# Rescheduling of the edge-count build, the layer-0 scale and gate work, and the last attention group's ELU epilogue across engines

A Trainium2 kernel in raw Bass, reviewed for correctness before it was run.

## The reference

~~~python
import numpy as np
import jax
import jax.numpy as jnp
def _softmax(x, axis=-1):
    return jax.nn.softmax(x, axis=axis)
def _gelu(x):
    return jax.nn.gelu(x, approximate=True)
def _silu(x):
    return jax.nn.silu(x)
def _sigmoid(x):
    return jax.nn.sigmoid(x)
def _layernorm(x, axis=-1, eps=1e-05):
    m = jnp.mean(x, axis=axis, keepdims=True)
    v = jnp.var(x, axis=axis, keepdims=True)
    return (x - m) / jnp.sqrt(v + eps)
def _scatter_add(tgt, idx, src, axis=0):
    return tgt.at[idx].add(src)
def _segment_sum(src, seg, n):
    return jax.ops.segment_sum(src, seg, n)
kernel_name = 'mk_gnn_preln_d4_gnn_r8_f192fe'
def setup_inputs(seed: int=0):
    np.random.seed(seed)
    _w = jnp.asarray
    def _rec_inputs():
        import jax
        import jax.numpy as jnp
        _gk = jax.random.key(seed)
        x = -0.0004776 + 1.001 * jax.random.normal(jax.random.fold_in(_gk, 1), (1250, 1024), jnp.float32)
        src = jax.random.randint(jax.random.fold_in(_gk, 2), (20000,), 0, 1250, jnp.int32)
        dst = jax.random.randint(jax.random.fold_in(_gk, 3), (20000,), 0, 1250, jnp.int32)
        _o = jnp.argsort(dst, stable=True)
        src = src[_o]
        dst = dst[_o]
        edge_weight = -0.000130211 + 0.031236 * jax.random.normal(jax.random.fold_in(_gk, 13), (20000,), jnp.float32)
        return (x, src, dst, edge_weight)
    x, src, dst, edge_weight = _rec_inputs()
    def _L0_gnn_setup():
        import jax, jax.numpy as jnp
        import numpy as np
        N_DIM = 1024
        NHID = 512
        NUM_K = 4
        DIA_LEN = [50] * 60
        N_NODES = sum(DIA_LEN)
        def _build_edge_index(dia_len):
            pieces = []
            off = 0
            for L in dia_len:
                idx = np.arange(off, off + L)
                src = np.repeat(idx, L)
                dst = np.tile(idx, L)
                m = src != dst
                pieces.append(np.stack([src[m], dst[m]], axis=0))
                off += L
            return np.concatenate(pieces, axis=1).astype(np.int32)
        def _graph_gcn(x, row, col, gw, gb, n_nodes):
            deg = jax.ops.segment_sum(jnp.ones(row.shape[0], x.dtype), col, num_segments=n_nodes)
            dis = jnp.maximum(deg, 1.0) ** (-0.5)
            norm = dis[row] * dis[col]
            x_i = x[col]
            x_j = x[row]
            alpha = jnp.tanh(x_i @ gw[:x.shape[1]] + x_j @ gw[x.shape[1]:] + gb)
            msg = norm[:, None] * alpha * x_j
            return jax.ops.segment_sum(msg, col, num_segments=n_nodes)
        key = jax.random.key(seed)
        ks = jax.random.split(key, 6)
        emotions_feat = jax.random.normal(ks[0], (N_NODES, N_DIM), dtype=jnp.float32)
        qmask = jax.random.uniform(ks[1], (max(DIA_LEN), len(DIA_LEN), 2), dtype=jnp.float32)
        edge_index = jnp.asarray(_build_edge_index(DIA_LEN))
        s1 = 1.0 / np.sqrt(N_DIM)
        W1 = jax.random.uniform(ks[2], (N_DIM, NHID), minval=-s1, maxval=s1, dtype=jnp.float32)
        b1 = jax.random.uniform(ks[3], (NHID,), minval=-s1, maxval=s1, dtype=jnp.float32)
        s2 = 1.0 / np.sqrt(2 * NHID)
        gate_w = jax.random.uniform(ks[4], (NUM_K, 2 * NHID, 1), minval=-s2, maxval=s2, dtype=jnp.float32)
        gate_b = jax.random.uniform(ks[5], (NUM_K, 1), minval=-s2, maxval=s2, dtype=jnp.float32)
        return {'emotions_feat': emotions_feat, 'qmask': qmask, 'edge_index': edge_index, 'epoch': 0, 'W1': W1, 'b1': b1, 'gate_w': gate_w, 'gate_b': gate_b}
    _L0_gnn_all = _L0_gnn_setup()
    _L0_gnn_in = {k: v for k, v in _L0_gnn_all.items() if k in ('qmask', 'W1', 'b1', 'gate_w', 'gate_b')}
    del _L0_gnn_all
    def _L1_gnn_setup():
        import jax, jax.numpy as jnp
        import numpy as np
        INDIM = 1024
        OUTDIM = 1024
        NNZ = 8192
        N = 6250
        key = jax.random.key(seed)
        k1, k2, k3, k4, k5 = jax.random.split(key, 5)
        x = jax.random.normal(k1, (N, INDIM), dtype=jnp.float32)
        stdv = np.sqrt(6.0 / (INDIM + OUTDIM))
        nnz_weight = jax.random.uniform(k2, (NNZ,), dtype=jnp.float32, minval=-stdv, maxval=stdv)
        bias = jax.random.normal(k3, (OUTDIM,), dtype=jnp.float32) * 0.02
        row = jax.random.randint(k4, (NNZ,), 0, OUTDIM, dtype=jnp.int64)
        col = jax.random.randint(k5, (NNZ,), 0, INDIM, dtype=jnp.int64)
        edge_index = jnp.stack([row, col])
        return {'x': x, 'nnz_weight': nnz_weight, 'bias': bias, 'edge_index': edge_index}
    _L1_gnn_all = _L1_gnn_setup()
    _L1_gnn_in = {k: v for k, v in _L1_gnn_all.items() if k in ('bias',)}
    del _L1_gnn_all
    def _L2_gnn_setup():
        import jax, jax.numpy as jnp
        import numpy as np
        N_NODES = 1250
        N_EDGES = 20000
        DIM = 1024
        key = jax.random.key(seed)
        k1, k2, k3 = jax.random.split(key, 3)
        x = jax.random.normal(k1, (N_NODES, DIM), dtype=jnp.float32)
        edge_index = jax.random.randint(k2, (2, N_EDGES), 0, N_NODES, dtype=jnp.int64)
        W = jax.random.normal(k3, (DIM, DIM), dtype=jnp.float32) * (1.0 / np.sqrt(DIM))
        b = jnp.zeros((DIM,), dtype=jnp.float32)
        return {'x': x, 'edge_index': edge_index, 'W': W, 'b': b}
    _L2_gnn_all = _L2_gnn_setup()
    _L2_gnn_in = {k: v for k, v in _L2_gnn_all.items() if k in ('W', 'b')}
    del _L2_gnn_all
    def _L3_gnn_setup():
        import jax, jax.numpy as jnp
        import numpy as np
        NEG_SLOPE = 0.1
        EPS = 1e-05
        key = jax.random.key(seed)
        k1, k2, k3, k4, k5 = jax.random.split(key, 5)
        N, E, DIN, DOUT = (1250, 20000, 1024, 1024)
        x = jax.random.normal(k1, (N, DIN), dtype=jnp.float32)
        W = jax.random.normal(k2, (DIN, DOUT), dtype=jnp.float32) * 0.02
        a = jax.random.normal(k3, (1, 2 * DOUT), dtype=jnp.float32) * 0.02
        src = jax.random.randint(k4, (E,), 0, N, dtype=jnp.int64)
        dst = jax.random.randint(k5, (E,), 0, N, dtype=jnp.int64)
        return {'x': x, 'W': W, 'a': a, 'src': src, 'dst': dst}
    _L3_gnn_all = _L3_gnn_setup()
    _L3_gnn_in = {k: v for k, v in _L3_gnn_all.items() if k in ('W', 'a')}
    del _L3_gnn_all
    return {'x': x, 'src': src, 'dst': dst, 'edge_weight': edge_weight, 'L0_gnn_qmask': _L0_gnn_in['qmask'], 'L0_gnn_W1': _L0_gnn_in['W1'], 'L0_gnn_b1': _L0_gnn_in['b1'], 'L0_gnn_gate_w': _L0_gnn_in['gate_w'], 'L0_gnn_gate_b': _L0_gnn_in['gate_b'], 'L1_gnn_bias': _L1_gnn_in['bias'], 'L2_gnn_W': _L2_gnn_in['W'], 'L2_gnn_b': _L2_gnn_in['b'], 'L3_gnn_W': _L3_gnn_in['W'], 'L3_gnn_a': _L3_gnn_in['a']}
def reference(x, src, dst, edge_weight, L0_gnn_qmask, L0_gnn_W1, L0_gnn_b1, L0_gnn_gate_w, L0_gnn_gate_b, L1_gnn_bias, L2_gnn_W, L2_gnn_b, L3_gnn_W, L3_gnn_a):
    import jax
    import jax.numpy as jnp
    def _L0_gnn_ref(emotions_feat, qmask, edge_index, epoch, W1, b1, gate_w, gate_b):
        import jax, jax.numpy as jnp
        import numpy as np
        N_DIM = 1024
        NHID = 512
        NUM_K = 4
        DIA_LEN = [50] * 60
        N_NODES = sum(DIA_LEN)
        def _build_edge_index(dia_len):
            pieces = []
            off = 0
            for L in dia_len:
                idx = np.arange(off, off + L)
                src = np.repeat(idx, L)
                dst = np.tile(idx, L)
                m = src != dst
                pieces.append(np.stack([src[m], dst[m]], axis=0))
                off += L
            return np.concatenate(pieces, axis=1).astype(np.int32)
        def _graph_gcn(x, row, col, gw, gb, n_nodes):
            deg = jax.ops.segment_sum(jnp.ones(row.shape[0], x.dtype), col, num_segments=n_nodes)
            dis = jnp.maximum(deg, 1.0) ** (-0.5)
            norm = dis[row] * dis[col]
            x_i = x[col]
            x_j = x[row]
            alpha = jnp.tanh(x_i @ gw[:x.shape[1]] + x_j @ gw[x.shape[1]:] + gb)
            msg = norm[:, None] * alpha * x_j
            return jax.ops.segment_sum(msg, col, num_segments=n_nodes)
        row, col = (edge_index[0], edge_index[1])
        n_nodes = emotions_feat.shape[0]
        x1 = emotions_feat @ W1 + b1
        gnn_out = x1
        for kk in range(NUM_K):
            gnn_out = gnn_out + _graph_gcn(gnn_out, row, col, gate_w[kk], gate_b[kk], n_nodes)
        return jnp.concatenate([x1, gnn_out], axis=1)
    def _L1_gnn_ref(x, nnz_weight, bias, edge_index):
        import jax, jax.numpy as jnp
        import numpy as np
        INDIM = 1024
        OUTDIM = 1024
        NNZ = 8192
        N = 6250
        row, col = (edge_index[0], edge_index[1])
        W = jnp.zeros((OUTDIM, INDIM), dtype=nnz_weight.dtype).at[row, col].add(nnz_weight)
        return x @ W.T + bias
    def _L2_gnn_ref(x, edge_index, W, b):
        import jax, jax.numpy as jnp
        import numpy as np
        N_NODES = 1250
        N_EDGES = 20000
        DIM = 1024
        n = x.shape[0]
        loops = jnp.arange(n, dtype=edge_index.dtype)
        src = jnp.concatenate([edge_index[0], loops])
        dst = jnp.concatenate([edge_index[1], loops])
        deg = jax.ops.segment_sum(jnp.ones_like(dst, dtype=x.dtype), dst, num_segments=n)
        dinv = jnp.where(deg > 0, jax.lax.rsqrt(deg), jnp.zeros_like(deg))
        norm = dinv[src] * dinv[dst]
        h = x @ W
        msg = h[src] * norm[:, None]
        out = jax.ops.segment_sum(msg, dst, num_segments=n) + b
        return jax.nn.relu(out)
    def _L3_gnn_ref(x, W, a, src, dst):
        import jax, jax.numpy as jnp
        import numpy as np
        NEG_SLOPE = 0.1
        EPS = 1e-05
        N = x.shape[0]
        d = W.shape[1]
        h = x @ W
        a_l, a_r = (a[0, :d], a[0, d:])
        al = h @ a_l
        ar = h @ a_r
        e = jnp.exp(-jax.nn.leaky_relu(al[src] + ar[dst], negative_slope=NEG_SLOPE))
        rowsum = jax.ops.segment_sum(e, src, num_segments=N)
        h_prime = jax.ops.segment_sum(e[:, None] * h[dst], src, num_segments=N)
        h_prime = h_prime / (rowsum[:, None] + EPS)
        return jax.nn.elu(h_prime)
    edge_index = jnp.stack([src, dst])
    h = jnp.maximum(_layernorm(x, axis=-1), 0.0)
    x = x + _L0_gnn_ref(h, L0_gnn_qmask, edge_index, 0, L0_gnn_W1, L0_gnn_b1, L0_gnn_gate_w, L0_gnn_gate_b)
    h = jnp.maximum(_layernorm(x, axis=-1), 0.0)
    x = x + _L1_gnn_ref(h, edge_weight, L1_gnn_bias, edge_index)
    h = jnp.maximum(_layernorm(x, axis=-1), 0.0)
    x = x + _L2_gnn_ref(h, edge_index, L2_gnn_W, L2_gnn_b)
    h = jnp.maximum(_layernorm(x, axis=-1), 0.0)
    x = x + _L3_gnn_ref(h, L3_gnn_W, L3_gnn_a, src, dst)
    return x
_drawn_inputs = setup_inputs
def setup_inputs(seed=0):
    import zlib
    import numpy as np
    out = dict(_drawn_inputs(seed))
    spreads = {'L2_gnn_b': (0.0, 0.1)}
    factors = {'L0_gnn_b1': 3.548, 'L0_gnn_gate_b': 64.0, 'L1_gnn_bias': 3.03, 'L3_gnn_a': 15.022}
    for name, (base, spread) in spreads.items():
        noise = np.random.default_rng([zlib.crc32(name.encode()), seed]).standard_normal(out[name].shape)
        drawn = base * np.exp(spread * noise) if base else spread * noise
        out[name] = jnp.asarray(drawn.astype(out[name].dtype))
    for name, factor in factors.items():
        out[name] = (out[name] * factor).astype(out[name].dtype)
    return out
~~~

## The kernel before

This version passed the check below.

Parts that the change does not touch are left out, as marked.

~~~python
from contextlib import ExitStack
import concourse.bass as bass
from concourse import mybir
ALU = mybir.AluOpType
ACT = mybir.ActivationFunctionType
AX_X = mybir.AxisListType.X
F32 = mybir.dt.float32
F32R = mybir.dt.float32r
BF16 = mybir.dt.bfloat16
F16 = mybir.dt.float16
I32 = mybir.dt.int32
I16 = mybir.dt.int16
P = 128
D = 1024
HID = 512
GATES = 4
N = 1250
E = 20000
T = -(-N // P)
NP = T * P
KT = D // P
WT_TILES = KT
SPAN = 5
WINDOWS = N // SPAN
PER_GROUP = 10
CELL_GROUPS = WINDOWS // PER_GROUP
WEIGHT_GROUPS = -(-D // (PER_GROUP * SPAN))
GROUP_NODES = PER_GROUP * SPAN
CELLS = T * SPAN
WCELLS = KT * SPAN
EP = 125
EDGE_TILES = 2
EDGE_ROWS = E // EP // EDGE_TILES
SPARE = WINDOWS * EP - E
RING = 3
HALF_GROUP = PER_GROUP // 2
FIRST_STEP = 2
PER_STEP = 4
LEAD = 2
CHUNKS = 5
GENERAL_CHUNKS = E // (EP * CHUNKS)
HALF = NP // 2
HT = T // 2
BANK = 512
GRP = 2
GROUPS = T // GRP
GC = GRP * P
SLOTS = 5
TANH_LEAD = 3
AL_FIRST = T - 2
SCALES_AHEAD = {0: 1, 1: 2, 4: 3, 7: 4}
LAST_SUMS = (2, 3, 4, 0, 1)
EARLY = 3
TAIL = 3
LN_STEPS = 3
NORM_STEPS = 4
EPS_LN = 1e-5
EPS_GAT = 1e-5
SLOPE = 0.1
LOGIT_FLOOR = -887.2
KIB = 1024
def build_program(nc, x, src, dst, edge_weight, w1, b1, gate_w, gate_b, bias1, w2, b2, w3, att, out):
    ctx = ExitStack()
    base = -(-nc.sbuf_base // 64) * 64
    limit = nc.sbuf_usable_end
    R_Y = base
    R_W = R_Y + 80 * KIB
    R_C = R_W + 64 * KIB
    R_X = R_C + T * NP * 2
    R_S = R_X + 32 * KIB
    places = [R_S]
# ... lines 72 to 81 left out
    def sem(name):
        return ctx.enter_context(nc.semaphore(name))
    def sems(name, n):
        return [sem(f"{name}{i}") for i in range(n)]
    ps = ctx.enter_context(nc.psum_tensor("ps", [P, 8 * BANK], F32))
    x1_dram = nc.dram_tensor("x_after_0", (NP, D), F32).ap()
    x2_dram = nc.dram_tensor("x_after_1", (NP, D), F32).ap()
    x3_dram = nc.dram_tensor("x_after_2", (NP, D), F32).ap()
    count_dram = nc.dram_tensor("count_rows", (NP, NP), I16).ap()
    wt_dram = nc.dram_tensor("weight_rows", (NP, D), F32).ap()
# ... lines 92 to 109 left out
    PIECE = HALF * 4
# ... lines 111 to 134 left out
    count = at("count", [P, T, NP], I16, R_C)
    def packed(place):
        o = [place]
        def build(name, shape, dtype):
            size = 4 if dtype in (F32, F32R, I32) else 2
# ... lines 140 to 195 left out
    ones = small("ones", [P, P], F32)
    zeros = small("zeros", [P, P], BF16)
    stats = [small(f"stats{b}", [P, 2, 6], F32) for b in range(2)]
    mv = small("mv", [P, 2, 2], F32)
# ... lines 200 to 222 left out
    al_col = [small(f"al_col{b}", [P, 2], F32) for b in range(2)]
    rden = small("rden", [P, GRP, 2], F32)
    row_all = small("row_all", [P, D], F32)
    gb_col = small("gb_col", [P, 1], F32)
    consts_landed = sem("consts_landed")
    firsts_done = sem("firsts_done")
    consts_done = sem("consts_done")
    xin_landed = sems("xin_landed", 2)
# ... lines 231 to 308 left out
    norm_root_ready = sem("norm_root_ready")
    tanh_idle = sem("tanh_idle")
    dis_ready = sem("dis_ready")
    gw_landed = sem("gw_landed")
# ... lines 313 to 367 left out
    TRANSPOSED = ps[:, 6 * BANK:8 * BANK]
    PRODUCTS = [ps[:, (2 + 2 * b) * BANK:(4 + 2 * b) * BANK] for b in range(2)]
    PRODUCT = [None, PRODUCTS, PRODUCTS, PRODUCTS[::-1]]
    PRODUCT0 = [ps[:, (5 - b) * BANK:(6 - b) * BANK] for b in range(2)]
    COUNTS = ps[:, 0:NP]
    WEIGHTS = [ps[:, 3 * BANK:4 * BANK], ps[:, 7 * BANK:8 * BANK]]
    COUNT_T = COUNTS
    CELL_SUMS = ps[:, 0:2 * BANK].rearrange("p (n c) -> p n c", c=BANK)
    ROWS = ps[:, 2 * BANK:4 * BANK]
    COUNT_ROWS = ps[:, 2 * BANK:2 * BANK + NP // 2].bitcast(BF16)
    FIRST_ROWS = ps[:, 0:WINDOWS]
    PICKED = [ps[:, n * BANK:n * BANK + 2 * WINDOWS].rearrange("p (v w) -> p v w", w=WINDOWS) for n in (4, 1, 2, 3, 0)]
    MISSED = ps[:, 4 * BANK - 1:4 * BANK]
    BLOCKS = [(0, BANK), (BANK, 2 * BANK), (2 * BANK, NP)]
    SUMS = [ps[:, k * BANK:(k + 1) * BANK] for k in range(HT)]
    U_ALL = ps[:, HT * BANK:HT * BANK + HALF]
    AGG2 = [[ps[:, (4 * c + 2 * j) * BANK:(4 * c + 2 * j + 2) * BANK] for j in range(GRP)] for c in range(2)]
    AGG = [ps[:, 4 * j * BANK:(4 * j + 2) * BANK] for j in range(GRP)]
    DEN = [ps[:, (2 + j) * BANK:(2 + j) * BANK + 2] for j in range(GRP)]
    W_RAW = [None, wt_raw, w_raw, w_raw]
    W_HI = [None, wt_hi, w_hi, w_hi]
    W_LO = [None, wt_lo, w_lo, w_lo]
    def rows(t):
        return bass.ds(t * P, P)
    def last_group(a):
        return -(-min((a + 1) * P, N) // GROUP_NODES) - 1
    def groups_at(t, place, lead):
        g = PER_STEP * (t - FIRST_STEP) + place + lead
        return [g] if 0 <= g < CELL_GROUPS else []
    def tiles_behind(t, place, behind):
        g = PER_STEP * (t - FIRST_STEP) + place - behind
        return [a for a in range(T) if last_group(a) == g]
    def split_act(act, d, ks):
        for k in ks:
            if k % 2 == 0:
                act.wait_ge(w_landed[k // 2], 16 * (d.n + 1))
            nc.scalar.activation(W_HI[d.n][:, k, :], W_RAW[d.n][:, k, :], ACT.Copy).then_inc(w_hi_ready, 1)
    def split_dve(dve, d, ks):
        for k in ks:
            dve.wait_ge(w_hi_ready, KT * d.n + k + 1)
            nc.vector.tensor_tensor(W_LO[d.n][:, k, :], W_RAW[d.n][:, k, :], W_HI[d.n][:, k, :].bitcast(F32),
                                    ALU.subtract).then_inc(w_lo_ready, 1)
    def stats_dve(dve, d, i, b):
        t = 2 * i + b
        dve.wait_ge(xin_landed[b], 16 * d.pairs(i + 1))
        for half in range(2):
            nc.vector.bn_stats(stats[b][:, half, :], xin[b][:, half * 512:(half + 1) * 512]).then_inc(ln_chain, 1)
        settled(dve, ln_chain, LN_STEPS * d.tiles(t) + 2)
        nc.vector.bn_aggr(mv[:, b, :], stats[b][:, :, :].rearrange("p a s -> p (a s)")).then_inc(ln_chain, 1)
        dve.wait_ge(ln_chain, LN_STEPS * d.tiles(t) + 3)
        nc.vector.tensor_scalar(shift[:, b:b + 1], mv[:, b, 0:1], -1.0, None, ALU.mult).then_inc(shift_ready, 1)
    def variance_dve(dve, d, i):
        nc.vector.tensor_scalar(variance[:, :], mv[:, :, 1], EPS_LN, None, ALU.add).then_inc(var_ready, 1)
    def scale_dve(dve, d, i):
# ... lines 422 to 430 left out
        settled(dve, norm_chain0, done + 4)
        first = nc.vector.tensor_tensor(scale[:, :], rough[:, :], step[:, :], ALU.mult)
        if d.n == 2:
            first.then_inc(scale_first, 1)
            settled(dve, scale_first, HT + i + 1)
            nc.vector.tensor_tensor(scale_dis[:, :], scale[:, :], dis[:, 1, bass.ds(2 * i, 2)], ALU.mult).then_inc(scale_ready, 1)
        else:
            first.then_inc(scale_ready, 1)
    def scale_pool(pool, i):
        done = NORM_STEPS * i
        pool.wait_ge(var_ready, i + 1)
# ... lines 442 to 452 left out
    def root_act(act, d, i):
        act.wait_ge(var_ready, d.pairs(i) + 1)
        nc.scalar.activation(root[:, :], variance[:, :], ACT.Sqrt).then_inc(root_ready, 1)
    def h_act(act, d, i, b):
        act.wait_ge(shift_ready, d.tiles(2 * i + b + 1))
# ... lines 458 to 469 left out
    def transpose_pe(pe, d, i, b):
# ... lines 471 to 475 left out
        last.then_inc(h_transposed[b], 1)
    def product_pe(pe, d, i, b, first, transpose_next):
        t = 2 * i + b
        hi, lo = W_HI[d.n], W_LO[d.n]
        pe.wait_ge(hT_lo_ready, d.tiles(t + 1))
        pe.wait_ge(product_read[b], d.pairs(i))
        for k in range(KT):
            if k == KT // 2 and transpose_next is not None:
                transpose_next()
            if first:
                pe.wait_ge(w_lo_ready, KT * d.n + k + 1)
            for left, rights in ((hT_hi[b], (hi, lo)), (hT_lo[b], (hi,))):
# ... lines 488 to 676 left out
    def _(pool):
        nc.gpsimd.memset(ones[:, :], 1.0).then_inc(consts_done, 1)
        nc.gpsimd.memset(zeros[:, :], 0.0).then_inc(consts_done, 1)
        pool.wait_ge(consts_done, 1)
        nc.gpsimd.affine_select(out=ident[:, :], in_=ones[:, :], pattern=[[-1, P]], compare_op=ALU.is_equal, fill=0.0,
                                base=0, channel_multiplier=1).then_inc(consts_done, 1)
        nc.gpsimd.memset(ones_b[:, :], 1.0).then_inc(consts_done, 1)
        nc.gpsimd.memset(minus_half[:, :], -0.5).then_inc(firsts_done, 1)
        nc.gpsimd.iota(firsts_h[:, :], [[SPAN, WINDOWS]], base=0, channel_multiplier=0,
                       allow_small_or_imprecise_dtypes=True).then_inc(firsts_done, 1)
        nc.gpsimd.iota(row_no[:, :, :], [[EDGE_ROWS, EDGE_TILES], [-1, 2]], base=0, channel_multiplier=1,
                       allow_small_or_imprecise_dtypes=True).then_inc(firsts_done, 1)
        nc.gpsimd.iota(firsts[:, :], [[SPAN, WINDOWS]], base=0, channel_multiplier=0,
                       allow_small_or_imprecise_dtypes=True).then_inc(firsts_done, 1)
        nc.gpsimd.iota(iota_b[:, :], [[1, P]], base=0, channel_multiplier=0,
                       allow_small_or_imprecise_dtypes=True).then_inc(firsts_done, 1)
        nc.gpsimd.memset(countT[:, :, N:NP], 0).then_inc(firsts_done, 1)
        pool.wait_ge(consts_done, 3)
        nc.gpsimd.tensor_copy(ident_b[:, :], ident[:, :]).then_inc(consts_done, 1)
        pool.wait_ge(src_landed, 16)
        nc.gpsimd.tensor_copy(src_h[0:EDGE_ROWS, :, :], src_rows[0:EDGE_ROWS, :, :]).then_inc(src_ready, 1)
        pool.wait_ge(firsts_done, 1)
        scale_pool(pool, 0)
        pool.wait_ge(ew_landed, 16)
        ew_whole = ew_rows[0:EDGE_ROWS, :, :].rearrange("p t c -> p (t c)")
        part = [ew_part[0:EDGE_ROWS, n, :] for n in range(3)]
        left_over = [ew_rest[0:EDGE_ROWS, n, :] for n in range(2)]
        nc.gpsimd.tensor_copy(part[0], ew_whole).then_inc(parts_chain, 1)
        pool.wait_ge(parts_chain, 1)
        nc.gpsimd.tensor_tensor(left_over[0], ew_whole, part[0], ALU.subtract).then_inc(parts_chain, 1)
        pool.wait_ge(parts_chain, 2)
        nc.gpsimd.tensor_copy(part[1], left_over[0]).then_inc(parts_chain, 1)
        pool.wait_ge(parts_chain, 3)
        nc.gpsimd.tensor_tensor(left_over[1], left_over[0], part[1], ALU.subtract).then_inc(parts_chain, 1)
        pool.wait_ge(parts_chain, 4)
        nc.gpsimd.tensor_copy(part[2], left_over[1]).then_inc(parts_chain, 1)
        for a in range(T):
            if a in SCALES_AHEAD:
                scale_pool(pool, SCALES_AHEAD[a])
            pool.wait_ge(count_row_ready, a + 1)
            pool.dma_start(count_dram[a * P:(a + 1) * P, :], count_row[a % 2][:, :]).then_inc(count_stored[a % 2], 16)
            if a < WT_TILES:
                pool.wait_ge(weights_copied, a + 1)
                pool.dma_start(wt_dram[a * P:(a + 1) * P, :], weight_row[a % 2][:, :]).then_inc(weights_stored[a % 2], 16)
        pool.wait_ge(complete_ready, 1)
        whole = pool.value_load(complete[0:1, 0:1], min_val=0, max_val=1)
        with pool.If(whole == 0):
            for b in range(2):
                pool.wait_ge(count_stored[b], 16 * HT)
            nc.gpsimd.iota(iota_f[:, :], [[1, NP]], base=0, channel_multiplier=0,
                           allow_small_or_imprecise_dtypes=True).then_inc(gen_consts, 1)
            pool.wait_ge(gen_consts, 1)
            nc.gpsimd.tensor_copy(iota_h[:, :], iota_f[:, :]).then_inc(gen_consts, 1)
            with pool.Fori(0, T) as a:
                settled(pool, gen_copied, 2 * (a + 1) + 1)
                nc.gpsimd.tensor_copy(count_row[0][:, :], count_f[:, :]).then_inc(gen_row_ready, 1)
            pool.wait_ge(gen_stored, 32 * T + 1)
        pool.sem_inc(built, 1)
        pool.wait_ge(copy_landed, 16 * T)
# ... lines 736 to 778 left out
        for b in range(2):
            pool.wait_ge(agg_stored[b], 16 * HT)
            pool.dma_start(att_all[b][:, :], att[0, b * D:(b + 1) * D].partition_broadcast(P)).then_inc(att_landed, 16)
        def sum_e(grp, s, first):
            n = T * grp + s
            settled(pool, att_e_ready, n + 1)
            if not first or s > 0:
                settled(pool, e_summed, n)
            if s == 0:
# ... lines 788 to 790 left out
            else:
                if not first:
                    settled(pool, gat_ready, GRP * grp)
                nc.gpsimd.tensor_tensor(e_sum[:, :], e_part[:, :], att_e[s][:, :], ALU.add).then_inc(e_summed, 1)
# ... lines 795 to 800 left out
    def _(act):
        d = dense[0]
        def take_cells(g):
            act.wait_ge(cells_used, g + 1)
            width = CELLS + WCELLS
            windows = CELL_SUMS[:, :, 0:HALF_GROUP * width].rearrange("p n (w c) -> p n w c", c=width)
            def moved(to, some, first, tiles):
                d0 = g * GROUP_NODES
                return nc.scalar.activation(
                    to[:, :, d0:d0 + GROUP_NODES].rearrange("p s (n w d) -> p n w s d", n=2, d=SPAN),
                    windows[:, :, :, first:first + tiles * SPAN].rearrange("p n w (s d) -> p n w s d", d=SPAN), ACT.Copy)
            moved(countT, windows, 0, T).then_inc(counts_copied, 1)
            if g < WEIGHT_GROUPS:
# ... lines 814 to 827 left out
        def place_bias(t):
            if t < 2:
                act.wait_ge(banks_opened, t + 1)
            if t == 0:
                act.wait_ge(bias_landed, 16)
            elif t > 1:
                act.wait_ge(product_read[t % 2], t // 2)
            act.wait_ge(scale_ready, t // 2 + 1)
            nc.scalar.activation(PRODUCT0[t % 2], b1_all[:, :], ACT.Identity,
                                 scale=bias_scale[:, t // 2, t % 2:t % 2 + 1]).then_inc(bias_placed, 1)
        def place_act(t, place):
            for n in groups_at(t, place, 0):
                take_cells(n)
            for a in tiles_behind(t, place, 1):
                if a < WT_TILES:
                    take_weight_rows(a)
            for a in tiles_behind(t, place, 2):
                take_count_rows(a)
        h_act(act, d, 0, 0)
        transposed_act(act, d, 0, 0)
        h_act(act, d, 0, 1)
        for k in range(KT):
            if k == 2:
                place_bias(0)
            if k % 2 == 0:
                act.wait_ge(w_landed[k // 2], 16)
            nc.scalar.activation(w1_hi[:, k, :], w1_raw[:, k, :], ACT.Copy).then_inc(w_hi_ready, 1)
        act.wait_ge(ends_picked, 2)
        for n in range(2):
            nc.scalar.activation(edges[0:EP, n, :], PICKED[n][0:EP, 1, :], ACT.Copy).then_inc(picked_copied, 1)
        act.wait_ge(parts_picked, 3)
        for n in range(2, 5):
            nc.scalar.activation(edges[0:EP, n, :], PICKED[n][0:EP, 1, :], ACT.Copy).then_inc(picked_copied, 1)
        def widen_rows():
            act.wait_ge(ids_chain, 3)
            nc.scalar.activation(row_ids[0:EP, :, :], low_i[0:EP, :].unsqueeze(2).to_broadcast([EP, WINDOWS, 2]), ACT.Copy).then_inc(ids_ready, 1)
        def widen_parts():
            act.wait_ge(blend_chain, 6)
            nc.scalar.activation(ew_ids[0:EP, :, :, :], edges[0:EP, 2:5, :].rearrange("p n w -> p w n").unsqueeze(3).to_broadcast([EP, WINDOWS, 3, 2]),
                                 ACT.Copy).then_inc(ids_ready, 1)
        for t in range(T):
            if t + 1 < T:
                transposed_act(act, d, (t + 1) // 2, (t + 1) % 2)
            place_act(t, 0)
            if t > 0:
                take_x1(t - 1)
            place_act(t, 1)
            if t + 2 < T:
                h_act(act, d, (t + 2) // 2, t % 2)
            if t + 1 < T and t % 2 == 0:
                place_bias(t + 1)
            if t == 0:
                widen_rows()
                widen_parts()
            if t == FIRST_STEP:
                act.wait_ge(complete_ready, 1)
                whole = act.value_load(complete[0:1, 0:1], min_val=0, max_val=1)
            place_act(t, 2)
            if t + 1 < T and t % 2 == 1:
                place_bias(t + 1)
            place_act(t, 3)
        with act.If(whole == 0):
            act.wait_ge(count_row_ready, T)
            for b in range(2):
                act.wait_ge(weights_stored[b], 16 * WT_TILES // 2)
            act.sem_inc(gen_copied, 1)
            act.sem_inc(gen_countT_ready, 1)
            with act.Fori(0, T) as a:
                act.wait_ge(gen_summed, a + 1)
                act.wait_ge(gen_stored, 32 * a + 1)
                nc.scalar.activation(count_f[:, :], COUNTS, ACT.Copy,
                                     accum_out=deg[:, bass.ds(a, 1)]).then_inc(gen_copied, 1)
                for n in range(2):
                    last = nc.scalar.activation(weight_row[0][:, n * BANK:(n + 1) * BANK], WEIGHTS[n], ACT.Copy)
                last.then_inc(gen_copied, 1)
                act.wait_ge(gen_transposed, a + 1)
                nc.scalar.activation(countT[:, :, bass.ds(a * P, P)], COUNT_T.rearrange("p (s n) -> p s n", n=P),
                                     ACT.Copy).then_inc(gen_countT_ready, 1)
            act.wait_ge(gen_countT_ready, T + 1)
            act.wait_ge(gen_stored, 32 * T + 1)
        act.sem_inc(built, 1)
        act.wait_ge(norm_chain, 2)
        nc.scalar.activation(norm_root[:, :, :], norm[:, :, :], ACT.Sqrt).then_inc(norm_root_ready, 1)
        nc.scalar.activation(rden[:, 0, 0:1], zeros[:, 0:1], ACT.Tanh).then_inc(tanh_idle, 1)
        def g_split(t):
            nc.scalar.activation(g_hi[:, t, :], g[:, t, :], ACT.Identity,
                                 scale=dis[:, 0, t:t + 1]).then_inc(g_hi_ready, 1)
        def tanh(q, r, h, s):
            k = s % SLOTS
            act.wait_ge(mask_used[k], 2 * q + s // SLOTS)
            if s == 0:
                act.wait_ge(u_spread, q + 1)
            if h == 0:
                act.wait_ge(gates_ready, T * r + s + 1)
            nc.scalar.activation(mask[k][:, :], U_ALL, ACT.Tanh, bias=v[:, s:s + 1]).then_inc(tanh_ready, 1)
        def mask_hi_of(q, s):
            k = s % SLOTS
            act.wait_ge(mask_ready, T * q + s + 1)
            nc.scalar.activation(mask_hi[k][:, :], mask[k][:, :], ACT.Copy).then_inc(mask_hi_ready, 1)
        def half_act(q, r, h, split, last=False):
            for s in range(T):
                if isinstance(q, int) and q == 0 and s == 0:
                    pass
                elif s < T - 1:
                    mask_hi_of(q, s + 1)
                elif not last:
                    mask_hi_of(q + 1, 0)
                if s < T - TANH_LEAD:
                    tanh(q, r, h, s + TANH_LEAD)
# ... lines 937 to 940 left out
                if last:
                    if 1 <= s <= KT // 2:
                        split_act(act, dense[1], [2 * s - 2, 2 * s - 1])
                    if s >= T - TANH_LEAD + 1:
                        h_act(act, dense[1], 0, s - (T - TANH_LEAD + 1))
                if not split:
                    continue
                if h == 1 and s >= HT:
                    t = s - HT
                    act.wait_ge(sum_read, HT * q - HT + t + 1)
                    act.wait_ge(mask_used[t % SLOTS], 2 * q + 1)
                    g_split(t)
                if h == 0 and 1 <= s < 1 + HT:
                    act.wait_ge(sum_read, HT * q - HT + s)
                    g_split(s - 1 + HT)
        tanh(0, 0, 0, 0)
        act.wait_ge(dis_ready, 1)
        act.wait_ge(product_read[0], 1)
        g_split(0)
        act.wait_ge(count_stored[0], 16 * HT)
        tanh(0, 0, 0, 1)
        mask_hi_of(0, 0)
        act.wait_ge(product_read[1], 1)
        g_split(1)
        act.wait_ge(product_ready[0], HT)
        tanh(0, 0, 0, 2)
        take_x1(T - 1)
        mask_hi_of(0, 1)
        half_act(0, 0, 0, False)
        with act.Fori(0, GATES - 1) as r:
            half_act(2 * r + 1, r, 1, True)
            half_act(2 * r + 2, r + 1, 0, True)
        half_act(2 * GATES - 1, GATES - 1, 1, False, last=True)
        transposed_act(act, dense[1], 0, 0)
        root_act(act, dense[1], 0)
        dense_act(act, dense[1], lambda i, b: None, dense[2])
        def y_act(d, i, b):
            t = 2 * i + b
            act.wait_ge(product_ready[b], d.pairs(i + 1))
            act.wait_ge(scale_ready, d.pairs(i) + 1)
            if d.n == 2:
                nc.scalar.activation(y_all[:, bass.ds(t, 1), 0, :].rearrange("p a n -> p (a n)"), PRODUCT[d.n][b], ACT.Identity,
# ... lines 983 to 1016 left out
        ALL = slice(0, D)
        def gat_take(m, j, cols=ALL, first=True):
            act.wait_ge(gat_ready, m + 1)
            if first:
                nc.scalar.activation(rden[:, j, 0:1], DEN[j][:, 0:1], ACT.Copy).then_inc(den_taken, 1)
            nc.scalar.activation(gat_sums[j][:, cols], AGG[j][:, cols], ACT.Copy).then_inc(gat_read, 1)
        def elu_act(m, j, cols=ALL):
            act.wait_ge(gat_neg_ready, m + 1)
            nc.scalar.activation(elu_neg[j][:, cols], elu_neg[j][:, cols], ACT.Exp).then_inc(gat_exp_ready, 1)
            nc.scalar.activation(gat_sums[j][:, cols], gat_sums[j][:, cols], ACT.Relu,
                                 scale=rden[:, j, 1:2]).then_inc(gat_pos_ready, 1)
        def attention_act(grp, steps, first, last):
            for s in steps:
                if s < T - 1:
# ... lines 1031 to 1033 left out
                att_hi_of(grp, s)
                if first and s == HT + 2:
                    act.wait_ge(al_spread, 2)
                    nc.scalar.activation(al_all[:, AL_FIRST * P:NP], TRANSPOSED[:, 0:NP - AL_FIRST * P],
                                         ACT.Copy).then_inc(al_all_ready, 1)
                if not first and s == 2:
                    for j in range(GRP):
                        gat_take(GRP * (grp - 1) + j, j)
                if not first and s in (5, 6):
                    elu_act(GRP * (grp - 1) + s - 5, s - 5)
        def attention_start():
            nc.scalar.activation(rden[:, 0, 1:2], zeros[:, 0:1], ACT.Exp).then_inc(tanh_idle, 1)
            act.wait_ge(al_spread, 1)
            nc.scalar.activation(al_all[:, 0:AL_FIRST * P], TRANSPOSED, ACT.Copy).then_inc(al_all_ready, 1)
# ... lines 1048 to 1059 left out
        act.wait_ge(gat_ready, T + 1)
        nc.scalar.activation(elu_neg[1][:, end], AGG[1][:, end], ACT.Exp, scale=rden[:, 1, 1:2]).then_inc(gat_exp_ready, 1)
        nc.scalar.activation(gat_sums[1][:, end], AGG[1][:, end], ACT.Relu, scale=rden[:, 1, 1:2]).then_inc(gat_pos_ready, 1)
    @block.vector
    def _(dve):
        dve.wait_ge(consts_done, 5)
        d0 = dense[0]
        def rows_before():
            dve.wait_ge(dst_landed, 16)
            nc.vector.tensor_copy(row_last[0:EDGE_ROWS, :], dst_rows[0:EDGE_ROWS, :, EP - 1]).then_inc(dst_chain, 1)
            nc.vector.tensor_copy(dst_h[0:EDGE_ROWS, :, :], dst_rows[0:EDGE_ROWS, :, :]).then_inc(dst_chain, 1)
            dve.wait_ge(firsts_done, 6)
            dve.wait_ge(dst_chain, 1)
            for t in range(EDGE_TILES):
# ... lines 1074 to 1135 left out
        def count_rows_of(a):
# ... lines 1137 to 1139 left out
            nc.vector.tensor_copy(count_b[a % 2][:, :, :], countT[:, :, a * P:(a + 1) * P]).then_inc(count_b_ready, 1)
        def place_dve(t, place):
            for n in groups_at(t, place, LEAD):
                cells(n)
            for a in tiles_behind(t, place, 1):
                count_rows_of(a)
        def gates(t, count):
            if not isinstance(count, int) or count > 0:
                dve.wait_ge(gates_ready, count)
# ... lines 1149 to 1169 left out
        for t in range(T):
            place_dve(t, 0)
            if t == T - 2:
                gates(2, 2)
            place_dve(t, 1)
            if t == T - 2:
                gates(3, 3)
            if t + 2 < T:
                stats_dve(dve, d0, (t + 2) // 2, t % 2)
                if t % 2 == 1:
                    dve.wait_ge(scale_ready, (t + 1) // 2)
                    variance_dve(dve, d0, (t + 2) // 2)
            if t == 0:
                blend_ends()
            if t + 1 < T:
                transposed_dve(dve, d0, (t + 1) // 2, (t + 1) % 2)
            if t == 0:
                name_cells()
                blend_parts()
            if t == 1:
                judge()
            if t == T - 4:
                dve.wait_ge(complete_ready, 1)
                whole = dve.value_load(complete[0:1, 0:1], min_val=0, max_val=1)
            if t == T - 2:
                gates(4, 4)
            place_dve(t, 2)
            place_dve(t, 3)
            if t == T - 3:
                dve.wait_ge(gw_landed, 16)
                dve.wait_ge(consts_landed, 16)
                nc.vector.tensor_copy(gb_col[:, :], gb[:, 0:1]).then_inc(gb_chain, 1)
                dve.wait_ge(gb_chain, 1)
                gates(0, 0)
                gates(1, 1)
        with dve.If(whole == 0):
            dsel = sel
            STEPS = 8
            dve.wait_ge(gen_consts, 2)
            with dve.Fori(0, T) as a:
                with dve.Fori(0, GENERAL_CHUNKS) as c:
                    n = a * GENERAL_CHUNKS + c
                    dve.wait_ge(gen_landed, 48 * (n + 1))
                    dve.wait_ge(gen_used, n + 1)
                    nc.vector.tensor_copy(ends[0:EP, :, :], ends_raw[0:EP, :, :]).then_inc(gen_chain, 1)
                    nc.vector.tensor_copy(gen_part[0:EP, 0, :], gen_ew[0:EP, :]).then_inc(gen_chain, 1)
                    dve.wait_ge(gen_chain, STEPS * n + 2)
# ... lines 1217 to 1272 left out
        def half_dve(q, h, nxt, last=False):
# ... lines 1274 to 1277 left out
            for s in range(T):
# ... lines 1279 to 1294 left out
                if s == 0 and not (isinstance(q, int) and q == 0):
                    take_sums(q - 1, 1 - h)
                if isinstance(q, int) and q == 0:
                    if s + 2 < T:
                        g_rest(s + 2, s + 2)
                    if s < T - 6:
                        gates(s + 6, s + 6)
                if nxt is None:
                    continue
                if 1 <= s < 1 + HT:
                    t = s - 1 + (HT if h == 0 else 0)
                    if s == 1:
                        dve.wait_ge(sum_read, HT * q)
                        dve.wait_ge(gb_chain, nxt + 1)
                        dve.wait_ge(u_spread, q + 1)
                    gates(t, T * nxt + t)
                    if h == 0:
                        g_rest(t, T * nxt + t)
                if h == 1 and s >= HT:
                    g_rest(s - HT, T * nxt + s - HT)
        gates(5, 5)
        dve.wait_ge(counts_copied, CELL_GROUPS)
        mask_of(0, 0, 0)
        g_rest(0, 0)
        mask_rest(0, 0)
        mask_of(0, 0, 1)
        g_rest(1, 1)
        mask_rest(0, 1)
        half_dve(0, 0, None)
        dve.wait_ge(first_stored, 16 * T)
        with dve.Fori(0, GATES - 1) as r:
            half_dve(2 * r + 1, 1, r + 1)
            half_dve(2 * r + 2, 0, r + 1)
        half_dve(2 * GATES - 1, 1, None, last=True)
        take_sums(2 * GATES - 1, 1, LAST_SUMS, slice(0, 1))
        transposed_dve(dve, dense[1], 0, 0)
        take_sums(2 * GATES - 1, 1, LAST_SUMS, slice(1, HT))
        scale_dve(dve, dense[1], 0)
        d1 = dense[1]
        def residual(i, b):
            dve.wait_ge(res_landed[b], 16 * d1.residual_pairs(i + 1))
# ... lines 1336 to 1416 left out
        GAT_STEPS = 2
        ALL = slice(0, D)
        def elu_start(m, j, cols=ALL, first=True):
            if first:
                dve.wait_ge(den_taken, m + 1)
                nc.vector.tensor_scalar(rden[:, j, 0:1], rden[:, j, 0:1], EPS_GAT, None, ALU.add).then_inc(gat_chain, 1)
                dve.wait_ge(gat_chain, GAT_STEPS * m + 1)
                nc.vector.reciprocal(rden[:, j, 1:2], rden[:, j, 0:1]).then_inc(gat_chain, 1)
                dve.wait_ge(gat_chain, GAT_STEPS * m + 2)
            dve.wait_ge(gat_read, m + 1)
            nc.vector.tensor_scalar(elu_neg[j][:, cols], gat_sums[j][:, cols], rden[:, j, 1:2], 0.0, ALU.mult, ALU.min
                                    ).then_inc(gat_neg_ready, 1)
        def elu_end(m, grp, j, cols=ALL):
            dve.wait_ge(gat_landed[j], 16 * (grp + 1))
            dve.wait_ge(gat_exp_ready, m + 1)
            nc.vector.scalar_tensor_tensor(elu_neg[j][:, cols], elu_neg[j][:, cols], -1.0, xres[j][:, cols], ALU.add, ALU.add
                                           ).then_inc(elu_added, 1)
            dve.wait_ge(elu_added, m + 1)
            dve.wait_ge(gat_pos_ready, m + 1)
            nc.vector.tensor_tensor(xres[j][:, cols], elu_neg[j][:, cols], gat_sums[j][:, cols], ALU.add).then_inc(gat_added, 1)
        def attention_dve(grp, steps, first, last):
            for s in steps:
                if s < T - 2:
                    logits(grp, s + 2)
                elif not last:
                    if s == T - 2 and not first:
                        dve.wait_ge(al_all_ready, 2)
                    logits(grp + 1, s + 2 - T)
                if s < T - 1:
                    att_of(grp, s + 1)
                elif not last:
                    att_of(grp + 1, 0)
                att_rest(grp, s)
                if not first and s == 4:
                    for j in range(GRP):
                        elu_start(GRP * (grp - 1) + j, j)
                if not first and s in (7, 8):
                    elu_end(GRP * (grp - 1) + s - 7, grp - 1, s - 7)
        def attention_start():
            dve.wait_ge(al_ready, AL_FIRST)
            dve.wait_ge(count_landed, 16 * HT)
            dve.wait_ge(al_all_ready, 1)
            logits(0, 0)
            logits(0, 1)
            att_of(0, 0)
            attention_dve(0, range(EARLY), True, False)
        dense_dve(dve, d3, scores, late=attention_start)
        dve.wait_ge(al_ready, T)
        attention_dve(0, range(EARLY, T), True, False)
        with dve.Fori(1, GROUPS - 1) as grp:
            attention_dve(grp, range(T), False, False)
        attention_dve(GROUPS - 1, range(T), False, True)
        elu_start(T - 2, 0)
        elu_end(T - 2, GROUPS - 1, 0)
        elu_start(T - 1, 1, slice(0, HID))
        elu_end(T - 1, GROUPS - 1, 1, slice(0, HID))
        end = slice(HID, D)
        nc.vector.tensor_scalar(xres[1][:, end], xres[1][:, end], 1.0, None, ALU.subtract).then_inc(elu_added, 1)
        dve.wait_ge(elu_added, T + 1)
# ... lines 1476 to 1481 left out
    def _(pe):
        pe.wait_ge(consts_done, 5)
        d0 = dense[0]
        def sum_rows_below():
# ... lines 1486 to 1489 left out
            last.then_inc(first_rows_ready, 1)
        def pick(place, of):
            for t in range(EDGE_TILES):
                last = nc.tensor.matmul(place[0:EP].rearrange("p v w -> p (v w)"), of(t),
                                        picks[0:EDGE_ROWS, t, :, :].rearrange("p v w -> p (v w)"),
                                        start=(t == 0), stop=(t == EDGE_TILES - 1))
# ... lines 1496 to 1536 left out
        def count_rows_pe(a):
# ... lines 1538 to 1542 left out
            last.then_inc(count_transposed, 1)
        def place_pe(t, place):
            for n in groups_at(t, place, 0):
                cells_pe(n)
            for a in tiles_behind(t, place, 1):
                if a < WT_TILES:
                    weight_rows_pe(a)
            for a in tiles_behind(t, place, 2):
                count_rows_pe(a)
        def spread_u(q, h):
# ... lines 1553 to 1558 left out
        def open_bank(b):
            nc.tensor.matmul(PRODUCT0[b], zeros[:, :], zeros[:, 0:1].to_broadcast([P, HID]), start=True, stop=True).then_inc(banks_opened, 1)
        def x1_pe(t):
            b = t % 2
# ... lines 1563 to 1588 left out
        for t in range(T):
            if t == FIRST_STEP + 1:
                pe.wait_ge(complete_ready, 1)
                whole = pe.value_load(complete[0:1, 0:1], min_val=0, max_val=1)
            x1_pe(t)
        with pe.If(whole == 0):
# ... lines 1595 to 1598 left out
            with pe.Fori(0, T) as a:
                pe.wait_ge(gen_copied, 2 * a + 1)
                pe.wait_ge(gen_countT_ready, a + 1)
                for lo, hi in BLOCKS:
                    nc.tensor.matmul(COUNTS[:, lo:hi], zeros[:, :], iota_h[:, lo:hi], start=True, stop=False, skip_group_check=True)
                for half, (lo, hi) in zip(WEIGHTS, weight_blocks):
                    nc.tensor.matmul(half, zeros[:, :], iota_h[:, lo:hi], start=True, stop=False, skip_group_check=True)
                with pe.Fori(0, GENERAL_CHUNKS) as c:
                    n = a * GENERAL_CHUNKS + c
# ... lines 1608 to 1616 left out
                for lo, hi in BLOCKS:
                    nc.tensor.matmul(COUNTS[:, lo:hi], zeros[:, :], iota_h[:, lo:hi], start=False, stop=True, skip_group_check=True)
                for half, (lo, hi) in zip(WEIGHTS, weight_blocks):
                    last = nc.tensor.matmul(half, zeros[:, :], iota_h[:, lo:hi], start=False, stop=True, skip_group_check=True)
                last.then_inc(gen_summed, 1)
                pe.wait_ge(gen_copied, 2 * a + 2)
# ... lines 1623 to 1717 left out
        def row_sums(j):
            return nc.tensor.matmul(DEN[j], e_sum[:, j * P:(j + 1) * P], ones[:, 0:2], start=True, stop=True)
        def gat_pe(grp, first):
            for s in range(T):
                if first:
                    pe.wait_ge(product_read[s % 2], dense[3].pairs(s // 2 + 1))
                    if s == HT:
# ... lines 1725 to 1727 left out
                for j in range(GRP):
                    if s == 0 and not first:
                        pe.wait_ge(gat_read, GRP * grp - GRP + j + 1)
                    last = gat_step(s, j, range(2))
# ... lines 1732 to 1755 left out
_INS = ["x", "src", "dst", "edge_weight", "L0_gnn_W1", "L0_gnn_b1", "L0_gnn_gate_w", "L0_gnn_gate_b", "L1_gnn_bias",
        "L2_gnn_W", "L2_gnn_b", "L3_gnn_W", "L3_gnn_a"]
def kernel(**inputs):
# ... lines 1759 to 1763 left out
    for name in _INS:
        a = np.ascontiguousarray(inputs[name])
        arrays[f"in_{name}"] = a
        args.append(nc.dram_tensor(f"in_{name}", a.shape, mybir.dt.from_np(a.dtype), kind="ExternalInput").ap())
    out = nc.dram_tensor("out_x", (N, D), F32, kind="ExternalOutput").ap()
# ... lines 1769 to 1772 left out
~~~

## The change

The change retimes a hand-synchronised four-layer GNN kernel without altering its arithmetic. The cell pipeline starts two places later through `SHIFT`, so layer 0's dense work starts sooner. The Pool scale work, the first bias placement, `gates(5, 5)`, an activation-table preload and the first mask steps move to slots where their engines would otherwise wait. In the last attention group the previous group's ELU finish moves behind all the attention steps, so that PE receives its last operands earlier.

~~~diff
--- before.py
+++ after.py
@@ -35,8 +35,9 @@
 RING = 3
 HALF_GROUP = PER_GROUP // 2
 FIRST_STEP = 2
 PER_STEP = 4
+SHIFT = 2
 LEAD = 2
 CHUNKS = 5
 GENERAL_CHUNKS = E // (EP * CHUNKS)
 HALF = NP // 2
@@ -47,9 +48,9 @@
 GC = GRP * P
 SLOTS = 5
 TANH_LEAD = 3
 AL_FIRST = T - 2
-SCALES_AHEAD = {0: 1, 1: 2, 4: 3, 7: 4}
+SCALES_AHEAD = {0: (1, 2), 3: (3,), 7: (4,)}
 LAST_SUMS = (2, 3, 4, 0, 1)
 EARLY = 3
 TAIL = 3
 LN_STEPS = 3
@@ -391,12 +392,12 @@
         return bass.ds(t * P, P)
     def last_group(a):
         return -(-min((a + 1) * P, N) // GROUP_NODES) - 1
     def groups_at(t, place, lead):
-        g = PER_STEP * (t - FIRST_STEP) + place + lead
+        g = PER_STEP * (t - FIRST_STEP) + place - SHIFT + lead
         return [g] if 0 <= g < CELL_GROUPS else []
     def tiles_behind(t, place, behind):
-        g = PER_STEP * (t - FIRST_STEP) + place - behind
+        g = PER_STEP * (t - FIRST_STEP) + place - SHIFT - behind
         return [a for a in range(T) if last_group(a) == g]
     def split_act(act, d, ks):
         for k in ks:
             if k % 2 == 0:
@@ -694,10 +695,8 @@
         pool.wait_ge(consts_done, 3)
         nc.gpsimd.tensor_copy(ident_b[:, :], ident[:, :]).then_inc(consts_done, 1)
         pool.wait_ge(src_landed, 16)
         nc.gpsimd.tensor_copy(src_h[0:EDGE_ROWS, :, :], src_rows[0:EDGE_ROWS, :, :]).then_inc(src_ready, 1)
-        pool.wait_ge(firsts_done, 1)
-        scale_pool(pool, 0)
         pool.wait_ge(ew_landed, 16)
         ew_whole = ew_rows[0:EDGE_ROWS, :, :].rearrange("p t c -> p (t c)")
         part = [ew_part[0:EDGE_ROWS, n, :] for n in range(3)]
         left_over = [ew_rest[0:EDGE_ROWS, n, :] for n in range(2)]
@@ -709,11 +708,13 @@
         pool.wait_ge(parts_chain, 3)
         nc.gpsimd.tensor_tensor(left_over[1], left_over[0], part[1], ALU.subtract).then_inc(parts_chain, 1)
         pool.wait_ge(parts_chain, 4)
         nc.gpsimd.tensor_copy(part[2], left_over[1]).then_inc(parts_chain, 1)
+        pool.wait_ge(firsts_done, 1)
+        scale_pool(pool, 0)
         for a in range(T):
-            if a in SCALES_AHEAD:
-                scale_pool(pool, SCALES_AHEAD[a])
+            for i in SCALES_AHEAD.get(a, ()):
+                scale_pool(pool, i)
             pool.wait_ge(count_row_ready, a + 1)
             pool.dma_start(count_dram[a * P:(a + 1) * P, :], count_row[a % 2][:, :]).then_inc(count_stored[a % 2], 16)
             if a < WT_TILES:
                 pool.wait_ge(weights_copied, a + 1)
@@ -846,9 +847,9 @@
         h_act(act, d, 0, 0)
         transposed_act(act, d, 0, 0)
         h_act(act, d, 0, 1)
         for k in range(KT):
-            if k == 2:
+            if k == 6:
                 place_bias(0)
             if k % 2 == 0:
                 act.wait_ge(w_landed[k // 2], 16)
             nc.scalar.activation(w1_hi[:, k, :], w1_raw[:, k, :], ACT.Copy).then_inc(w_hi_ready, 1)
@@ -867,11 +868,14 @@
                                  ACT.Copy).then_inc(ids_ready, 1)
         for t in range(T):
             if t + 1 < T:
                 transposed_act(act, d, (t + 1) // 2, (t + 1) % 2)
-            place_act(t, 0)
+            if t < T - 1:
+                place_act(t, 0)
             if t > 0:
                 take_x1(t - 1)
+            if t == T - 1:
+                place_act(t, 0)
             place_act(t, 1)
             if t + 2 < T:
                 h_act(act, d, (t + 2) // 2, t % 2)
             if t + 1 < T and t % 2 == 0:
@@ -885,8 +889,10 @@
             place_act(t, 2)
             if t + 1 < T and t % 2 == 1:
                 place_bias(t + 1)
             place_act(t, 3)
+            if t == T - 2:
+                nc.scalar.activation(rden[:, 0, 1:2], zeros[:, 0:1], ACT.Sqrt).then_inc(tanh_idle, 1)
         with act.If(whole == 0):
             act.wait_ge(count_row_ready, T)
             for b in range(2):
                 act.wait_ge(weights_stored[b], 16 * WT_TILES // 2)
@@ -907,9 +913,8 @@
             act.wait_ge(gen_stored, 32 * T + 1)
         act.sem_inc(built, 1)
         act.wait_ge(norm_chain, 2)
         nc.scalar.activation(norm_root[:, :, :], norm[:, :, :], ACT.Sqrt).then_inc(norm_root_ready, 1)
-        nc.scalar.activation(rden[:, 0, 0:1], zeros[:, 0:1], ACT.Tanh).then_inc(tanh_idle, 1)
         def g_split(t):
             nc.scalar.activation(g_hi[:, t, :], g[:, t, :], ACT.Identity,
                                  scale=dis[:, 0, t:t + 1]).then_inc(g_hi_ready, 1)
         def tanh(q, r, h, s):
@@ -957,10 +962,10 @@
         act.wait_ge(dis_ready, 1)
         act.wait_ge(product_read[0], 1)
         g_split(0)
         act.wait_ge(count_stored[0], 16 * HT)
+        mask_hi_of(0, 0)
         tanh(0, 0, 0, 1)
-        mask_hi_of(0, 0)
         act.wait_ge(product_read[1], 1)
         g_split(1)
         act.wait_ge(product_ready[0], HT)
         tanh(0, 0, 0, 2)
@@ -1192,8 +1197,9 @@
                 dve.wait_ge(complete_ready, 1)
                 whole = dve.value_load(complete[0:1, 0:1], min_val=0, max_val=1)
             if t == T - 2:
                 gates(4, 4)
+                gates(5, 5)
             place_dve(t, 2)
             place_dve(t, 3)
             if t == T - 3:
                 dve.wait_ge(gw_landed, 16)
@@ -1311,9 +1317,8 @@
                     if h == 0:
                         g_rest(t, T * nxt + t)
                 if h == 1 and s >= HT:
                     g_rest(s - HT, T * nxt + s - HT)
-        gates(5, 5)
         dve.wait_ge(counts_copied, CELL_GROUPS)
         mask_of(0, 0, 0)
         g_rest(0, 0)
         mask_rest(0, 0)
@@ -1449,10 +1454,13 @@
                 att_rest(grp, s)
                 if not first and s == 4:
                     for j in range(GRP):
                         elu_start(GRP * (grp - 1) + j, j)
-                if not first and s in (7, 8):
+                if not first and not last and s in (7, 8):
                     elu_end(GRP * (grp - 1) + s - 7, grp - 1, s - 7)
+            if last:
+                for j in range(GRP):
+                    elu_end(GRP * (grp - 1) + j, grp - 1, j)
         def attention_start():
             dve.wait_ge(al_ready, AL_FIRST)
             dve.wait_ge(count_landed, 16 * HT)
             dve.wait_ge(al_all_ready, 1)
~~~

## The check

The check is the build for the chip, then a run in the instruction-level simulator with its race detector on. The run must end, and the outputs must be finite and agree with the reference within bounds. The ways it can end:

A. it passes
B. a data race: two accesses to the same memory (SBUF, PSUM or DRAM) that nothing orders, a PSUM bank conflict among them
C. a semaphore race: a wait that different increments can meet, or an increment or clear that is not ordered with a wait and can change what the wait sees
D. deadlock or hang: instructions wait on each other for ever, whether the build finds the cycle, the simulator stops, or the run times out
E. NaN or inf turns up in an output or on the way
F. wrong values: finite, but they differ from the reference by more than the check allows
G. a read of memory that was never written or still holds another tile's data, or an access out of bounds
H. the build refuses the kernel: no space, an operand or instruction that the hardware rules do not allow, or a check of the builder such as low-precision accumulation
I. the chip stops the program with an error

## The review, before the run

**Cell pipeline shift.** With T = 10 and 25 groups, let pos = 4(t−2)+place.
- DVE makes group g at pos g. PE and ACT use it at pos g+2, the same distance as before.
- Group 24 is made at (8,0) and used at (8,2). Count tile 9 comes last, at pos 28 = (9,0), so every group and tile still has a slot.
- ACT now runs `take_x1(8)` before `take_count_rows(9)`. The two need separate PE results, so no cycle forms.
- Banks 2–3 are next needed by the first SUMS matmuls. Those need `mask_hi_of(0, 0)`, which follows the count-row read in ACT order.

**Pool scales.**
- `scale_pool(2)` needs `var_ready` 3, which DVE gives in t=3 after place 1. That point does not wait on the Pool's first count store.
- `scale_pool(3)` follows the a=2 stores (ACT (4,3)) and precedes `place_bias(6)`, which comes after (5,2).
- `scale_pool(4)` follows the a=6 stores (ACT (7,1)) and precedes `place_bias(8)`, which comes after (7,2).
- Scales stay in order 0..4, so the chain counts hold.
- `scale_pool(0)` now follows the parts chain, which needs only `ew_landed`. Moving `place_bias(0)` to k=6 releases weight splits earlier.

**Gates, masks, preload.**
- `gates(5, 5)` keeps its count and reads tile 5, taken at ACT t=6.
- `mask_hi_of(0, 0)` needs only the first tanh and its DVE mask. It stays behind the `count_stored[0]` wait.
- The Sqrt preload replaces the Tanh one, so `tanh_idle` still receives two increments. It shares `rden[:, 0, 1:2]` with the later Exp on the same in-order engine, with many round trips between. sqrt(0) is finite.
- One residue: cells(24) now follows `gates(0, 0)`, which sits behind `gw_landed`. If that load's unseen guard waited for all cells, this would deadlock.

**Attention epilogue: the least trusted place.** `gat_sums[j]` is one buffer per j, reused by every group.
- ACT writes it in `gat_take`, guarded only by `act.wait_ge(gat_ready, m + 1)`.
- DVE last reads it in `elu_end`: `nc.vector.tensor_tensor(xres[j][:, cols], elu_neg[j][:, cols], gat_sums[j][:, cols], ALU.add)`, which increments `gat_added`. `gat_take` never waits on `gat_added`.

Previously the write-after-read was ordered indirectly. `elu_end` for the previous group ran at s = 7 and 8, before `att_rest(grp, 9)`. PE needs that last operand to finish the group and raise `gat_ready`. So `gat_ready` for m implied that the previous `elu_end` on that j had finished.

In the last group (grp = 4) the order is now `att_rest(4, 9)`, then `elu_end(6, 3, 0)`, then `elu_end(7, 3, 1)`. PE can finish m = 8 and raise `gat_ready` to 9 while DVE is still in `elu_end(6, 3, 0)`. ACT's `gat_take` for m = 8 may then overwrite `gat_sums[0]` under that read. It must write this buffer, because `elu_start(T - 2, 0)` waits `gat_read` 9 and reads all of `gat_sums[0]`.

ACT's earlier waits do not close the gap. `elu_act(6, 0)` precedes the read it would need to follow. The last `att_hi_of` depends on `att_of(4, 9)`, issued at s = 8. The Pool's `e_sum` path depends on the attention values, not on `elu_end`. As the Trainium skill's architecture page says, engines run independently and only semaphores order them.

For j = 1 the hazard closes if `gat_take(9, 1)` follows `elu_act(8, 0)`. That waits `gat_neg_ready` 9, which DVE raises after both `elu_end` calls. For j = 0 no such link is visible. An unseen `gat_added` wait in ACT's tail would save it, and the old order made one unnecessary.

Moving the ELU finish creates no deadlock: its exp and relu inputs come from ACT at s = 5 and 6.

Chances: A 0.20, B 0.66, C 0.02, D 0.06, E 0.01, F 0.03, G 0.01, H 0.01, I 0.00.

Forecast: B

## The result

The version failed with a data race.

~~~text
RaceCondition: Single-core race (core 0)
WRITE(gat_sums0_134) without proper synchronization with prior op READ(gat_sums0_134) which is DVE instruction #1206, but this WRITE is only synchronized with DVE instructions through #1204.
Prior Instruction I-4391 : DVE TensorTensor wait:S[gat_pos_ready]>=7 out=[dt.float32@xres0_51_set:[[1024, 128], [1, 1024]]] in=[dt.float32@elu_neg0_136_set:[[1024, 128], [1, 1024]], dt.float32@gat_sums0_134_set:[[1024, 128], [1, 1024]]] op=AluOpType.add  update:S[gat_added]++1
Current Instruction I-2291 : ACT Activation out=[dt.float32@gat_sums0_134_set:[[1024, 128], [1, 1024]]] in=[dt.float32@ps_set:[[4096, 128], [1, 1024]], 0, 1, 0] func=ActivationFunctionType.Copy  update:S[gat_read]++1
~~~

## The repair

A later version passed the same check. Against the failing version:

~~~diff
--- before.py
+++ after.py
@@ -1051,20 +1051,22 @@
             act.wait_ge(al_spread, 1)
             nc.scalar.activation(al_all[:, 0:AL_FIRST * P], TRANSPOSED, ACT.Copy).then_inc(al_all_ready, 1)
             exps(0, 0)
             attention_act(0, range(EARLY), True, False)
         dense_act(act, dense[3], lambda i, b: y_act(dense[3], i, b), late=attention_start)
         attention_act(0, range(EARLY, T), True, False)
         with act.Fori(1, GROUPS - 1) as grp:
             attention_act(grp, range(T), False, False)
         attention_act(GROUPS - 1, range(T), False, True)
+        act.wait_ge(gat_added, T - GRP - 1)
         gat_take(T - 2, 0)
         elu_act(T - 2, 0)
+        act.wait_ge(gat_added, T - GRP)
         gat_take(T - 1, 1, slice(0, HID))
         elu_act(T - 1, 1, slice(0, HID))
         end = slice(HID, D)
         act.wait_ge(gat_ready, T + 1)
         nc.scalar.activation(elu_neg[1][:, end], AGG[1][:, end], ACT.Exp, scale=rden[:, 1, 1:2]).then_inc(gat_exp_ready, 1)
         nc.scalar.activation(gat_sums[1][:, end], AGG[1][:, end], ACT.Relu, scale=rden[:, 1, 1:2]).then_inc(gat_pos_ready, 1)
     @block.vector
     def _(dve):
         dve.wait_ge(consts_done, 5)
~~~

## Why

**The fault.** `gat_sums[0]` and `gat_sums[1]` are single buffers that every attention group reuses. ACT fills one in `gat_take`, which waits only on `act.wait_ge(gat_ready, m + 1)`. DVE reads it for the last time in `elu_end`, in the add that does `.then_inc(gat_added, 1)`. No printed wait of the failing `gat_take` names `gat_added`, so the write-after-read was ordered only through a longer chain.

Before the change that chain held. In the last group (T = 10, GRP = 2, GROUPS = 5, so grp = 4), `elu_end(6, 3, 0)` ran at s = 7 and `elu_end(7, 3, 1)` at s = 8. Both came before `att_rest(4, 9)` on the in-order DVE stream. PE needs that last operand before it can finish tile 8 and raise `gat_ready` to 9. So `gat_ready` >= 9 also meant that the old sums had been read.

The change made the condition `if not first and not last and s in (7, 8):` and put both `elu_end` calls after the loop, under `if last:`. DVE order became `att_rest(4, 9)`, `elu_end(6, 3, 0)`, `elu_end(7, 3, 1)`. Now `gat_ready` can reach 9 while DVE has yet to read `gat_sums[0]`.

**The tool's message.** The prior read is a DVE add of `elu_neg0` and `gat_sums0` into `xres0`, waiting `gat_pos_ready` >= 7. That value is m + 1, so m = 6 and the call is `elu_end(6, 3, 0)`. The write is a full-width ACT Copy from PSUM into `gat_sums0` that raises `gat_read`. The next such copy after m = 6 is `gat_take(T - 2, 0)`, m = 8. The tool finds it ordered only through DVE #1204, while the read is #1206. That fits a chain ending just ahead of the moved calls.

**The repair.** `act.wait_ge(gat_added, T - GRP - 1)` waits for 7 before `gat_take(T - 2, 0)`. `elu_end` raises `gat_added` once per tile in tile order, so 7 means the add for m = 6 is complete. This is a cure: it makes the write wait for the very read that the tool named. It keeps the new DVE order and did not deadlock in the passing run: the exp and relu that `elu_end(6, 3, 0)` waits for come from `elu_act(6, 0)`, which ACT issues at s = 5 of the same group, before the new wait.

The second line, `act.wait_ge(gat_added, T - GRP)`, waits for 8 before `gat_take(T - 1, 1, slice(0, HID))`. By the printed order it looks redundant. `elu_act(T - 2, 0)` before it waits `gat_neg_ready` >= 9, which DVE raises in `elu_start(T - 2, 0)`, after both `elu_end` calls. No run of the repair without this line is shown.

The other hunks have nothing to do with the fault, among them `SHIFT`, `SCALES_AHEAD`, the moved `gates(5, 5)`, the Sqrt preload and the mask order. The repaired version keeps them all and passes.

**Not settled.** The PE lines that raise `gat_ready` and the body of `att_rest` are left out, so the link from `att_rest(4, 9)` to `gat_ready` is inferred from the code order and the message. Which instruction #1204 is cannot be counted from the text. No run shows whether values were actually corrupted.

## On a chip

Yes, it could do harm: ACT could overwrite `gat_sums[0]` before or during the add for tile 6, giving that tile's rows the sums of tile 8; nothing in the printed code would report it. This rests on the code and on the Trainium skill's page "Trainium Architecture — The Big Picture", which says that engines run independently, order themselves only through semaphores, and that unsynchronised access to one memory is a real hazard. Whether PE and ACT would be fast enough to hit the window is not shown.

## The review in hindsight

The review forecast B and named the pair that the tool reported: the ACT copy of `gat_take` for m = 8 against the DVE read in `elu_end(6, 3, 0)`. The deciding step was to ask what had ordered the reuse of `gat_sums[j]` before the change. It found the indirect link ("`elu_end` for the previous group ran at s = 7 and 8, before `att_rest(grp, 9)`") and saw that the new order placed the read after the operand that PE waits for.

It then ruled out the other ACT waits that might have closed the gap. It named what would save the version, a `gat_added` wait in ACT's tail, and the repair adds exactly that.

It kept the j = 1 hazard apart as closed by `gat_neg_ready` 9 if `gat_take(9, 1)` follows `elu_act(8, 0)`, which the repair's context lines show it does. The repair guards j = 1 as well, and no run tells whether that was needed. Its residual worry about `gw_landed` did not come true: the repaired version keeps that order and passes.

## What to carry to other kernels

When a change moves a consumer's last read later in its engine's stream, look for every buffer whose reuse was ordered only because that read came before some other signalled instruction. For each one, find the semaphore that the next writer waits on and trace the chain from its increment back to the completion of the read; a later place in program order is not by itself proof of that. If no such chain is found, make the writer wait on the reader's own completion semaphore, with the count worked out for that trip. Check the first and last trips separately when the order differs there.
